# Output-store completion signalling and reuse of the two-slot result buffer at the tail of the AdaLN/FFN kernel

A Trainium2 kernel in raw Bass, reviewed for correctness before it was run.

## The reference

~~~python
import numpy as np
import jax
import jax.numpy as jnp
def _softmax(x, axis=-1):
    return jax.nn.softmax(x, axis=axis)
def _gelu(x):
    return jax.nn.gelu(x, approximate=True)
def _silu(x):
    return jax.nn.silu(x)
def _sigmoid(x):
    return jax.nn.sigmoid(x)
def _layernorm(x, axis=-1, eps=1e-05):
    m = jnp.mean(x, axis=axis, keepdims=True)
    v = jnp.var(x, axis=axis, keepdims=True)
    return (x - m) / jnp.sqrt(v + eps)
def _scatter_add(tgt, idx, src, axis=0):
    return tgt.at[idx].add(src)
def _segment_sum(src, seg, n):
    return jax.ops.segment_sum(src, seg, n)
kernel_name = 'mk_adaln_ffn_d2_seqx_r8_ce6529'
def setup_inputs(seed: int=0):
    np.random.seed(seed)
    _w = jnp.asarray
    def _rec_inputs():
        import jax
        import jax.numpy as jnp
        _rk = jax.random.key(seed)
        x = -7.109e-05 + 0.9999 * jax.random.normal(jax.random.fold_in(_rk, 1), (8, 128, 512), jnp.float32)
        _lenS = 128 - jax.random.randint(jax.random.fold_in(_rk, 7), (8,), 0, max(1, 128 // 4) + 1, jnp.int32)
        _lenS2 = 128 - jax.random.randint(jax.random.fold_in(_rk, 8), (8,), 0, max(1, 128 // 4) + 1, jnp.int32)
        itok_B_9_3973 = jax.random.randint(jax.random.fold_in(_rk, 11), (8,), 9, 3974, jnp.int32)
        condB_codebook = -0.0625 + 0.715345 * jax.random.normal(jax.random.fold_in(_rk, 12), (8,), jnp.float32)
        return (x, itok_B_9_3973, condB_codebook)
    x, itok_B_9_3973, condB_codebook = _rec_inputs()
    def _L0_cond_setup():
        import jax, jax.numpy as jnp
        import numpy as np
        from jax import lax
        B, E, T = (32, 64, 512)
        K = 5
        PAD = (K - 1) // 2
        key = jax.random.key(seed)
        k1, k2, k3 = jax.random.split(key, 3)
        x = jax.random.normal(k1, (B, E, T), dtype=jnp.float32)
        length = jax.random.randint(k2, (B,), 1, T + 1, dtype=jnp.int64)
        conv_w = jax.random.normal(k3, (1, 1, K), dtype=jnp.float32) * (1.0 / np.sqrt(K))
        return {'x': x, 'length': length, 'conv_w': conv_w}
    _L0_cond_all = _L0_cond_setup()
    _L0_cond_in = {k: v for k, v in _L0_cond_all.items() if k in ('conv_w',)}
    del _L0_cond_all
    def _L0_ffn_setup():
        import jax, jax.numpy as jnp
        import numpy as np
        EPS = 1e-05
        def _act_quant(x):
            scale = 127.0 / jnp.clip(jnp.max(jnp.abs(x), axis=-1, keepdims=True), EPS)
            xq = jnp.clip(jnp.round(x * scale), -128.0, 127.0) / scale
            return x + jax.lax.stop_gradient(xq - x)
        def _weight_quant(w):
            scale = jnp.clip(jnp.mean(jnp.abs(w)), EPS)
            wq = jnp.clip(jnp.round(w / scale), -1.0, 1.0) * scale
            return w + jax.lax.stop_gradient(wq - w)
        def _bitlinear(x, w):
            return jnp.einsum('bsh,oh->bso', _act_quant(x), _weight_quant(w))
        key = jax.random.key(seed)
        k1, k2, k3, k4 = jax.random.split(key, 4)
        B, S, H, I = (4, 256, 512, 1376)
        x = jax.random.normal(k1, (B, S, H), dtype=jnp.float32)
        w_gate = jax.random.normal(k2, (I, H), dtype=jnp.float32) * (1.0 / np.sqrt(H))
        w_up = jax.random.normal(k3, (I, H), dtype=jnp.float32) * (1.0 / np.sqrt(H))
        w_down = jax.random.normal(k4, (H, I), dtype=jnp.float32) * (1.0 / np.sqrt(I))
        return {'x': x, 'w_gate': w_gate, 'w_up': w_up, 'w_down': w_down}
    _L0_ffn_all = _L0_ffn_setup()
    _L0_ffn_in = {k: v for k, v in _L0_ffn_all.items() if k in ('w_gate', 'w_up', 'w_down')}
    del _L0_ffn_all
    def _L1_cond_setup():
        import jax, jax.numpy as jnp
        import numpy as np
        GROUP = 128
        LORA_ALPHA = 32.0
        LORA_RANK = 64
        key = jax.random.key(seed)
        k1, k2, k3, k4 = jax.random.split(key, 4)
        O, I = (512, 512)
        x = jax.random.normal(k1, (4, 256, I), dtype=jnp.float32)
        weight = jax.random.normal(k2, (O, I), dtype=jnp.float32) * 0.02
        wg = weight.reshape(O, I // GROUP, GROUP)
        scale_log = jnp.log(jnp.clip(jnp.max(jnp.abs(wg), axis=2, keepdims=True), 1e-05))
        codebook = jnp.array([-1.0, -0.25, 0.0, 1.0], dtype=jnp.float32)
        lora_A = jax.random.normal(k3, (LORA_RANK, I), dtype=jnp.float32) * 0.02
        lora_B = jax.random.normal(k4, (O, LORA_RANK), dtype=jnp.float32) * 0.02
        return {'x': x, 'weight': weight, 'scale_log': scale_log, 'codebook': codebook, 'lora_A': lora_A, 'lora_B': lora_B}
    _L1_cond_all = _L1_cond_setup()
    _L1_cond_in = {k: v for k, v in _L1_cond_all.items() if k in ('weight', 'scale_log', 'lora_A', 'lora_B')}
    del _L1_cond_all
    def _L1_ffn_setup():
        import jax, jax.numpy as jnp
        import numpy as np
        SCALING = 16.0 / 8.0
        GAMMA = 1.0
        EPS = 1e-12
        key = jax.random.key(seed)
        ks = jax.random.split(key, 8)
        B, T, H, O = (4, 256, 512, 512)
        E_tot, E_act, r = (16, 4, 8)
        return {'x': jax.random.normal(ks[0], (B, T, H), jnp.float32), 'W_base': jax.random.normal(ks[1], (O, H), jnp.float32) * 0.02, 'b_base': jax.random.normal(ks[2], (O,), jnp.float32) * 0.02, 'lora_A': jax.random.normal(ks[3], (E_tot, r, H), jnp.float32) * 0.02, 'lora_B': jax.random.normal(ks[4], (E_tot, O, r), jnp.float32) * 0.02, 'router_W': jax.random.normal(ks[5], (E_tot, H), jnp.float32) * 0.02, 'router_b': jax.random.normal(ks[6], (E_tot,), jnp.float32) * 0.02, 'domain_prior': jax.random.uniform(ks[7], (E_tot,), jnp.float32), 'active': jnp.arange(E_act, dtype=jnp.int32)}
    _L1_ffn_all = _L1_ffn_setup()
    _L1_ffn_in = {k: v for k, v in _L1_ffn_all.items() if k in ('W_base', 'b_base', 'lora_A', 'lora_B', 'router_W', 'router_b', 'domain_prior', 'active')}
    del _L1_ffn_all
    return {'x': x, 'itok_B_9_3973': itok_B_9_3973, 'condB_codebook': condB_codebook, 'L0_cond_conv_w': _L0_cond_in['conv_w'], 'L0_ffn_w_gate': _L0_ffn_in['w_gate'], 'L0_ffn_w_up': _L0_ffn_in['w_up'], 'L0_ffn_w_down': _L0_ffn_in['w_down'], 'L1_cond_weight': _L1_cond_in['weight'], 'L1_cond_scale_log': _L1_cond_in['scale_log'], 'L1_cond_lora_A': _L1_cond_in['lora_A'], 'L1_cond_lora_B': _L1_cond_in['lora_B'], 'L1_ffn_W_base': _L1_ffn_in['W_base'], 'L1_ffn_b_base': _L1_ffn_in['b_base'], 'L1_ffn_lora_A': _L1_ffn_in['lora_A'], 'L1_ffn_lora_B': _L1_ffn_in['lora_B'], 'L1_ffn_router_W': _L1_ffn_in['router_W'], 'L1_ffn_router_b': _L1_ffn_in['router_b'], 'L1_ffn_domain_prior': _L1_ffn_in['domain_prior'], 'L1_ffn_active': _L1_ffn_in['active']}
def reference(x, itok_B_9_3973, condB_codebook, L0_cond_conv_w, L0_ffn_w_gate, L0_ffn_w_up, L0_ffn_w_down, L1_cond_weight, L1_cond_scale_log, L1_cond_lora_A, L1_cond_lora_B, L1_ffn_W_base, L1_ffn_b_base, L1_ffn_lora_A, L1_ffn_lora_B, L1_ffn_router_W, L1_ffn_router_b, L1_ffn_domain_prior, L1_ffn_active):
    import jax
    import jax.numpy as jnp
    def _L0_cond_ref(x, length, conv_w):
        import jax, jax.numpy as jnp
        import numpy as np
        from jax import lax
        B, E, T = (32, 64, 512)
        K = 5
        PAD = (K - 1) // 2
        mask = (jnp.arange(T)[None, :] < length[:, None]).astype(x.dtype)
        denom = length.astype(x.dtype)[:, None]
        y = jnp.einsum('bet,bt->be', x, mask) / denom
        yc = lax.conv_general_dilated(y[:, None, :], conv_w, window_strides=(1,), padding=[(PAD, PAD)], dimension_numbers=('NCH', 'OIH', 'NCH'))[:, 0, :]
        gate = jax.nn.sigmoid(yc)
        return x * gate[:, :, None]
    def _L0_ffn_ref(x, w_gate, w_up, w_down):
        import jax, jax.numpy as jnp
        import numpy as np
        EPS = 1e-05
        def _act_quant(x):
            scale = 127.0 / jnp.clip(jnp.max(jnp.abs(x), axis=-1, keepdims=True), EPS)
            xq = jnp.clip(jnp.round(x * scale), -128.0, 127.0) / scale
            return x + jax.lax.stop_gradient(xq - x)
        def _weight_quant(w):
            scale = jnp.clip(jnp.mean(jnp.abs(w)), EPS)
            wq = jnp.clip(jnp.round(w / scale), -1.0, 1.0) * scale
            return w + jax.lax.stop_gradient(wq - w)
        def _bitlinear(x, w):
            return jnp.einsum('bsh,oh->bso', _act_quant(x), _weight_quant(w))
        gate = jax.nn.silu(_bitlinear(x, w_gate))
        up = _bitlinear(x, w_up)
        return _bitlinear(gate * up, w_down)
    def _L1_cond_ref(x, weight, scale_log, codebook, lora_A, lora_B):
        import jax, jax.numpy as jnp
        import numpy as np
        GROUP = 128
        LORA_ALPHA = 32.0
        LORA_RANK = 64
        O, I = weight.shape
        lora_delta = lora_B @ lora_A * (LORA_ALPHA / LORA_RANK)
        cb = codebook / jnp.clip(jnp.max(jnp.abs(codebook)), 1e-08)
        scale = jnp.exp(scale_log)
        wg = (weight + lora_delta).reshape(O, I // GROUP, GROUP)
        normalized = wg / scale
        thresholds = (cb[:-1] + cb[1:]) * 0.5
        idx = jnp.searchsorted(thresholds, normalized, side='left')
        quantized = cb[idx]
        w = jax.lax.stop_gradient(quantized - normalized) + normalized
        w_q = (w * scale).reshape(O, I)
        w_eff = w_q + lora_delta
        return x @ w_eff.T
    def _L1_ffn_ref(x, W_base, b_base, lora_A, lora_B, router_W, router_b, domain_prior, active):
        import jax, jax.numpy as jnp
        import numpy as np
        SCALING = 16.0 / 8.0
        GAMMA = 1.0
        EPS = 1e-12
        y = jnp.einsum('bth,oh->bto', x, W_base) + b_base
        A = lora_A[active]
        Bm = lora_B[active]
        z = jnp.einsum('bth,erh->bter', x, A)
        contribs = jnp.einsum('bter,eor->bteo', z, Bm) * SCALING
        logits = jnp.einsum('bth,eh->bte', x, router_W) + router_b
        logits = logits[..., active]
        prior = domain_prior[active]
        alpha = jax.nn.softmax(jnp.log(prior + EPS) + logits / GAMMA, axis=-1)
        return y + jnp.einsum('bteo,bte->bto', contribs, alpha)
    x = x + _L0_ffn_ref(_L0_cond_ref(x, itok_B_9_3973, L0_cond_conv_w), L0_ffn_w_gate, L0_ffn_w_up, L0_ffn_w_down)
    x = x + _L1_ffn_ref(_L1_cond_ref(x, L1_cond_weight, L1_cond_scale_log, condB_codebook, L1_cond_lora_A, L1_cond_lora_B), L1_ffn_W_base, L1_ffn_b_base, L1_ffn_lora_A, L1_ffn_lora_B, L1_ffn_router_W, L1_ffn_router_b, L1_ffn_domain_prior, L1_ffn_active)
    return x
_drawn_inputs = setup_inputs
def setup_inputs(seed=0):
    import zlib
    import numpy as np
    out = dict(_drawn_inputs(seed))
    spreads = {}
    factors = {'L0_cond_conv_w': 32.942,
     'L1_ffn_b_base': 2.863,
     'L1_ffn_lora_A': 7.843,
     'L1_ffn_lora_B': 7.832,
     'L1_ffn_router_W': 8.0,
     'L1_ffn_router_b': 8.0,
     'L1_ffn_domain_prior': 8.0}
    for name, (base, spread) in spreads.items():
        noise = np.random.default_rng([zlib.crc32(name.encode()), seed]).standard_normal(out[name].shape)
        drawn = base * np.exp(spread * noise) if base else spread * noise
        out[name] = jnp.asarray(drawn.astype(out[name].dtype))
    for name, factor in factors.items():
        out[name] = (out[name] * factor).astype(out[name].dtype)
    return out
~~~

## The kernel before

This version failed with a semaphore race:

~~~text
SemaphoreRace: DVE (I-1957) waits for semaphore $129 stored >= 16, which can be met by SP (I-77) (incremented it to 16) and also by SP (I-79) (incremented it to 32): on hardware the wait may pass after either.
~~~

Parts that the change does not touch are left out, as marked.

~~~python
from contextlib import ExitStack
import concourse.bass as bass
from concourse import mybir
F32 = mybir.dt.float32
F32R = mybir.dt.float32r
BF16 = mybir.dt.bfloat16
I16 = mybir.dt.int16
I32 = mybir.dt.int32
ALU = mybir.AluOpType
ACT = mybir.ActivationFunctionType
AX = mybir.AxisListType
P = 128
NB, E, H = 8, 128, 512
F = 1376
KH = H // P
KF = -(-F // P)
FL = F - (KF - 1) * P
CHUNKS = [(0, 464), (464, 464), (928, 448)]
NC = len(CHUNKS)
NCB = 8
NT = NCB - 1
GROUP = 128
RANK0 = 64
NE, NACT, RK = 16, 4, 8
ZC = NACT * RK
ZL = ZC + NACT
MC = H + ZL
ZS = 3 * ZC + 2
TAPS = 5
NW = float(F * H)
QMAX = 127.0
EPS = 1e-5
DOWN_PARTS = [(0, 3, P), (3, 3, P), (6, 2, P), (8, 2, P), (KF - 1, 1, FL)]
def build(nc, x, length, codebook, conv_w, w_gate_t, w_up_t, w_down_t, cond_w, scale_log,
          lora0_a, lora0_b_t, w_base_t, b_base, lora1_a, lora1_b_t, router_w, router_b, prior,
          active, out):
    with ExitStack() as ctx:
        def sb(name, shape, dt=F32):
            return ctx.enter_context(nc.sbuf_tensor(name, shape, dt))
        def sem(name):
            return ctx.enter_context(nc.semaphore(name))
        bank = [ctx.enter_context(nc.psum_tensor(f"bank{i}", [P, 512], F32)) for i in range(8)]
        bank_hT = [bank[0][:].bitcast(BF16), bank[1][:].bitcast(BF16)]
        bank_down = bank[2]
        bank_xT = bank[3][:].bitcast(BF16)
        bank_zl = bank[3]
        bank_g = [bank[4], bank[6]]
        bank_u = [bank[5], bank[7]]
        xs = sb("xs", [P, NB, H])
        raw = [sb("raw_gate_down", [P, KF * H]), sb("raw_up", [P, KH * F])]
        raw_gate = raw[0][:, 0:KH * F].rearrange("p (k f) -> p k f", k=KH)
        raw_up = raw[1][:, :].rearrange("p (k f) -> p k f", k=KH)
        raw_down = raw[0][:, :].rearrange("p (j h) -> p j h", j=KF)
        cond = sb("cond", [P, KH, H])
        wcat = sb("wcat", [P, KH, MC])
        lora = [sb("lora_a_xq_i", [P, H]), sb("lora_bt_xq_b", [P, H])]
        lora_a, lora_bt = lora[0][0:RANK0, :], lora[1][0:RANK0, :]
        slog = sb("slog", [P, KH, KH])
        cb = sb("cb", [P, NCB])
        cw = sb("cw", [P, TAPS])
        len_i = sb("len_i", [P, NB], I32)
        act_i = sb("act_i", [P, NACT], I32)
        l1a = sb("l1a", [NE * RK, H])
        l1b = sb("l1b", [NE * RK, H])
        rw = sb("rw", [NE, H])
        pr = sb("pr", [NE, 2])
        bb = sb("bb", [1, H])
        t_iota = sb("t_iota", [P, H])
        diff = sb("diff", [P, P])
        pick = sb("pick", [P, NACT, RK])
        part = sb("part", [P, 1])
        ident = sb("ident", [P, P])
        ident_b = sb("ident_b", [P, P], BF16)
        ones = sb("ones", [P, P])
        bias_rows = sb("bias_rows", [1, ZS])
        low_row = sb("low_row", [P, 1])
        sign_row = sb("sign_row", [P, 1])
        tmp_row = sb("tmp_row", [P, 1])
        cbm = sb("cbm", [P, 4])
        cbn = sb("cbn", [P, NCB])
        th = sb("th", [P, NT])
        step = sb("step", [P, NT])
        step_h = sb("step_h", [P, NT], F32R)
        step_l = sb("step_l", [P, NT])
        diag_h = sb("diag_h", [P, NB, P], F32R)
        diag_l = sb("diag_l", [P, NT, P], F32R)
        scl = sb("scl", [P, KH, KH])
        scl_inv = sb("scl_inv", [P, KH, KH])
        delta = sb("delta", [P, KH, H])
        fr = sb("fr", [P, 4, KH * H], F32R)
        mask = [fr[:, i, :].rearrange("p (k h) -> p k h", k=KH) for i in range(4)]
        x1t_h = fr[:, 0:2, :].rearrange("p a (b k e) -> p (a b) k e", b=4, k=KH)
        x1t_l = fr[:, 2:4, :].rearrange("p a (b k e) -> p (a b) k e", b=4, k=KH)
        junk = sb("junk", [P, H])
        act_f = sb("act_f", [P, NACT])
        act_n = sb("act_n", [P, NACT])
        act8 = sb("act8", [P, NACT])
        sel_er = sb("sel_er", [P, ZS])
        sel_e = sb("sel_e", [NE, NACT])
        pr_bc = sb("pr_bc", [NE, 2, P])
        log_prior = sb("log_prior", [P, NACT])
        eps12 = sb("eps12", [P, 1])
        b_full = junk[0:ZS, :]
        b_high = sb("b_high", [ZS, H], F32R)
        b_stack = sb("b_stack", [ZS, H], F32R)
        len_f = sb("len_f", [P, NB])
        len_r = sb("len_r", [P, NB])
        ysum = sb("ysum", [P, NB])
        ymean = sb("ymean", [P, NB])
        band = sb("band", [P, P])
        band_t = sb("band_t", [P, P])
        yexp = sb("yexp", [P, NB])
        gate = sb("gate", [P, NB])
        rmax = sb("rmax", [P, NB])
        arow = sb("arow", [P, NB])
        qx = sb("qx", [P, NB])
        s_g = sb("s_g", [P, NB])
        s_u = sb("s_u", [P, NB])
        wsum = sb("wsum", [P, 3, len(DOWN_PARTS)])
        wtot = sb("wtot", [P, 3])
        wscale = sb("wscale", [P, 3])
        winv = sb("winv", [P, 3])
        w127 = sb("w127", [P, 3])
        tern_g = sb("tern_g", [P, KH, F], BF16)
        tern_u = sb("tern_u", [P, KH, F], BF16)
        tern_d = sb("tern_d", [P, KF, H], BF16)
        junk_a = tern_d[:].rearrange("p j h -> p (j h)")[:, 0:4 * H]
        tern_i = sb("tern_i", [P, 2, KH * CHUNKS[0][1]], I16)
        xq_i = lora[0][:].bitcast(I16).rearrange("p (i h) -> p i h", i=2)
        xq_b = lora[1][:].bitcast(BF16).rearrange("p (i h) -> p i h", i=2)
        xq_t = l1a[:].bitcast(BF16).rearrange("p (i k e) -> p i k e", i=2, k=KH)
        cond_flat = cond[:].rearrange("p k h -> p (k h)")
        silu = cond_flat[:, 0:2 * CHUNKS[0][1]].rearrange("p (i f) -> p i f", i=2)
        res = cond_flat[:, 2 * H:4 * H].rearrange("p (i h) -> p i h", i=2)
        hbuf = [raw[1][:, i * F:(i + 1) * F] for i in range(2)]
        h_i = raw[1][:, 2 * F:3 * F].bitcast(I16).rearrange("p (i f) -> p i f", i=2)
        h_b = raw[1][:, 3 * F:4 * F].bitcast(BF16).rearrange("p (i f) -> p i f", i=2)
        hmax = sb("hmax", [P, 2, NC])
        hred = sb("hred", [P, NB])
        harow = sb("harow", [P, NB])
        hrec = sb("hrec", [P, NB])
        hq = sb("hq", [P, NB])
        s_d = sb("s_d", [P, NB])
        h_t = delta[:].rearrange("p k h -> p (k h)")[:, 0:KF * P].bitcast(BF16)\
            .rearrange("p (i j e) -> p i j e", i=2, j=KF)
        m_h = sb("m_h", [P, KH, MC], F32R)
        m_l = sb("m_l", [P, KH, MC], F32R)
        wcat_flat = wcat[:].rearrange("p k c -> p (k c)")
        zstack = wcat_flat[:, 0:NB * ZS].rearrange("p (b c) -> p b c", b=NB)
        zl = wcat_flat[:, NB * ZS:NB * (ZS + ZL)].rearrange("p (b c) -> p b c", b=NB)
        zz = wcat_flat[:, NB * (ZS + ZL):NB * (ZS + ZL + ZC)].rearrange("p (b c) -> p b c", b=NB)
        lg = sb("lg", [P, NB, NACT])
        lmax = sb("lmax", [P, NB])
        ex = sb("ex", [P, NB, NACT])
        esum = sb("esum", [P, NB])
        alpha = sb("alpha", [P, NB, NACT])
        zz_h = diag_l[:].rearrange("p t c -> p (t c)")[:, 0:NB * ZC].rearrange("p (b c) -> p b c", b=NB)
        zt = diag_h[0:ZS, :, :]
        ld_cond, ld_lora, ld_slog, ld_cb = sem("ld_cond"), sem("ld_lora"), sem("ld_slog"), sem("ld_cb")
        ld_act, ld_conv, ld_exp, ld_wbase = sem("ld_act"), sem("ld_conv"), sem("ld_exp"), sem("ld_wbase")
        ld_x = [sem(f"ld_x{b}") for b in range(NB)]
        ld_gate = [sem(f"ld_gate{k}") for k in range(KH)]
        ld_up = [sem(f"ld_up{k}") for k in range(KH)]
        ld_down = [sem(f"ld_down{i}") for i in range(len(DOWN_PARTS))]
        stored = sem("stored")
        iota_done = sem("iota_done")
        ident_done = sem("ident_done")
        eps_done = sem("eps_done")
        delta_ps = sem("delta_ps")
        delta_done = sem("delta_done")
        scl_done = sem("scl_done")
        diag_done = sem("diag_done")
        sel_done = sem("sel_done")
        sel_ps = sem("sel_ps")
        sel_read = sem("sel_read")
        b_ps = sem("b_ps")
        b_done = sem("b_done")
        lp_done = sem("lp_done")
        mask_done = sem("mask_done")
        mask_used = sem("mask_used")
        weff_done = sem("weff_done")
        band_done = sem("band_done")
        conv_ps = sem("conv_ps")
        yexp_done = sem("yexp_done")
        wsum_done = [sem("gsum_done"), sem("usum_done"), sem("dsum_done")]
        wtot_ps = sem("wtot_ps")
        wtot_read = sem("wtot_read")
        winv_done = sem("winv_done")
        tern_int = sem("tern_int")
        tern_out = sem("tern_out")
        fold_ps = sem("fold_ps")
        folds_ps = sem("folds_ps")
        mh_done = sem("mh_done")
        ml_done = sem("ml_done")
        xq_done = sem("xq_done")
        xt_ps = sem("xt_ps")
        xt_done = sem("xt_done")
        gu_ps = sem("gu_ps")
        silu_done = sem("silu_done")
        hmul_done = sem("hmul_done")
        hscale_done = sem("hscale_done")
        hint_done = sem("hint_done")
        hb_done = sem("hb_done")
        ht_ps = sem("ht_ps")
        ht_done = sem("ht_done")
        down_ps = sem("down_ps")
        x1_done = sem("x1_done")
        x1t_ps = sem("x1t_ps")
        x1h_done = sem("x1h_done")
        x1l_done = sem("x1l_done")
        zl_ps = sem("zl_ps")
        zl_done = sem("zl_done")
        lmax_done = sem("lmax_done")
        ex_done = sem("ex_done")
        zs_done = sem("zs_done")
        zt_ps = sem("zt_ps")
        zt_done = sem("zt_done")
        y_ps = sem("y_ps")
        res_done = sem("res_done")
        dve_chain = sem("dve_chain")
        def chunk_no(b, c):
            return NC * b + c
        block = ctx.enter_context(nc.Block())
        @block.sync
        def _(sp):
            cond_v = cond_w.rearrange("(k p) h -> p k h", p=P)
            sp.dma_start(cond[:], cond_v).then_inc(ld_cond, 16)
            for b in range(2):
                sp.dma_start(xs[:, b, :], x[b]).then_inc(ld_x[b], 16)
            gate_v = w_gate_t.rearrange("(k p) f -> p k f", p=P)
            up_v = w_up_t.rearrange("(k p) f -> p k f", p=P)
            for k in range(KH):
                sp.dma_start(raw_gate[:, k, :], gate_v[:, k, :]).then_inc(ld_gate[k], 16)
            for b in range(2, NB):
                sp.dma_start(xs[:, b, :], x[b]).then_inc(ld_x[b], 16)
            sp.dma_start(wcat[:, :, 0:H], w_base_t.rearrange("(k p) c -> p k c", p=P)).then_inc(ld_wbase, 16)
            for k in range(KH):
                sp.dma_start(raw_up[:, k, :], up_v[:, k, :]).then_inc(ld_up[k], 16)
            sp.wait_ge(tern_out, NC)
            for i, (j0, n, rows) in enumerate(DOWN_PARTS):
                src = w_down_t[j0 * P:j0 * P + (n - 1) * P + rows, :].rearrange("(j p) h -> p j h", p=rows)
                sp.dma_start(raw_down[0:rows, j0:j0 + n, :], src).then_inc(ld_down[i], 16)
            for b in range(NB):
                sp.wait_ge(res_done, b + 1)
                sp.dma_start(out[b], res[:, b % 2, :]).then_inc(stored, 16)
            sp.wait_ge(stored, 16 * NB)
        @block.gpsimd
        def _(pool):
            pool.iota(diff[:], [[-1, P]], 0, 1, allow_small_or_imprecise_dtypes=True).then_inc(iota_done, 1)
            pool.iota(pick[:], [[0, NACT], [-1, RK]], 0, 1, allow_small_or_imprecise_dtypes=True).then_inc(iota_done, 1)
            pool.iota(part[:], [[0, 1]], 0, 1, allow_small_or_imprecise_dtypes=True).then_inc(iota_done, 1)
            pool.memset(sel_er[:], 0.0).then_inc(iota_done, 1)
            pool.iota(t_iota[:], [[1, H]], 0, 0, allow_small_or_imprecise_dtypes=True).then_inc(iota_done, 1)
            pool.memset(ones[:], 1.0).then_inc(iota_done, 1)
            pool.memset(bias_rows[:, 0:3 * ZC], 0.0).then_inc(iota_done, 1)
            pool.memset(bias_rows[:, 3 * ZC:ZS], 1.0).then_inc(iota_done, 1)
        @block.scalar
        def _(act):
            act.dma_start(lora_bt, lora0_b_t).then_inc(ld_lora, 16)
            act.dma_start(lora_a, lora0_a).then_inc(ld_lora, 16)
            act.dma_start(cb[:], codebook.partition_broadcast(P)).then_inc(ld_cb, 16)
            act.dma_start(slog[:], scale_log.rearrange("(k p) g one -> p k (g one)", p=P)).then_inc(ld_slog, 16)
            act.dma_start(act_i[:], active.partition_broadcast(P)).then_inc(ld_act, 16)
            act.dma_start(cw[:], conv_w.partition_broadcast(P)).then_inc(ld_conv, 16)
            act.dma_start(len_i[:], length.partition_broadcast(P)).then_inc(ld_conv, 16)
            act.dma_start(l1a[:], lora1_a).then_inc(ld_exp, 16)
            act.dma_start(l1b[:], lora1_b_t).then_inc(ld_exp, 16)
            act.dma_start(rw[:], router_w).then_inc(ld_exp, 16)
            act.dma_start(pr[:, 0:1], prior).then_inc(ld_exp, 16)
            act.dma_start(pr[:, 1:2], router_b).then_inc(ld_exp, 16)
            act.dma_start(bb[:], b_base).then_inc(ld_exp, 16)
            act.wait_ge(ld_slog, 16)
            act.activation(scl[:], slog[:], ACT.Exp).then_inc(scl_done, 1)
            for k in range(KH):
                act.wait_ge(delta_ps, k + 1)
                act.activation(delta[:, k, :], bank[4 + k % 2][:], ACT.Copy, scale=0.5).then_inc(delta_done, 1)
            def weight_sum(i, k, src, rows=P):
                n = src.shape[1] * (src.shape[2] if len(src.shape) > 2 else 1)
                dst = junk_a[0:rows, 0:n]
                if k > 0:
                    act.wait_ge(wsum_done[i], k)
                elif i > 0:
                    act.wait_ge(wsum_done[i - 1], KH)
                if len(src.shape) > 2:
                    dst = dst.rearrange("p (j h) -> p j h", j=src.shape[1])
                act.activation(dst, src, ACT.Abs, accum_out=wsum[0:rows, i, k:k + 1]).then_inc(wsum_done[i], 1)
            act.wait_ge(eps_done, 1)
            for k in range(KH):
                act.wait_ge(ld_gate[k], 16)
                weight_sum(0, k, raw_gate[:, k, :])
            act.wait_ge(conv_ps, 1)
            act.activation(yexp[:], bank[4][:, 0:NB], ACT.Exp, scale=-1.0).then_inc(yexp_done, 1)
            act.wait_ge(sel_read, 2)
            act.activation(log_prior[:], lg[:, 0, :], ACT.Ln, bias=eps12[:, 0:1]).then_inc(lp_done, 1)
            for k in range(KH):
                act.wait_ge(ld_up[k], 16)
                weight_sum(1, k, raw_up[:, k, :])
            for k in range(KH):
                act.wait_ge(fold_ps, k + 1)
                act.activation(m_h[:, k, 0:H], bank[k][:], ACT.Copy).then_inc(mh_done, 1)
            act.wait_ge(folds_ps, 1)
            act.activation(m_h[:, :, H:MC], bank[6][:, 0:KH * ZL].rearrange("p (k c) -> p k c", k=KH),
                           ACT.Copy).then_inc(mh_done, 1)
            def silu_chunk(b, c):
                n = chunk_no(b, c)
                w = CHUNKS[c][1]
                act.wait_ge(gu_ps, n + 1)
                if n >= 2:
                    act.wait_ge(hmul_done, n - 1)
                act.activation(silu[:, n % 2, 0:w], bank_g[n % 2][:, 0:w], ACT.Silu,
                               scale=s_g[:, b:b + 1]).then_inc(silu_done, 1)
            def hidden_round(b):
                act.wait_ge(hscale_done, b + 1)
                if b >= 2:
                    act.wait_ge(hb_done, b - 1)
                act.activation(h_i[:, b % 2, :], hbuf[b % 2], ACT.Copy,
                               scale=hq[:, b:b + 1]).then_inc(hint_done, 1)
            def hidden_evacuate(b):
                for half, (j0, j1) in enumerate(((0, 6), (6, KF - 1))):
                    act.wait_ge(ht_ps, 2 * b + half + 1)
                    if b >= 2 and half == 0:
                        act.wait_ge(down_ps, b - 1)
                    src = bank_hT[half]
                    if half == 1:
                        act.activation(h_t[0:FL, b % 2, KF - 1, :], src[0:FL, (j1 - j0) * P:(j1 - j0 + 1) * P],
                                       ACT.Copy).then_inc(ht_done, 1)
                    act.activation(h_t[:, b % 2, j0:j1, :],
                                   src[:, 0:(j1 - j0) * P].rearrange("p (j e) -> p j e", e=P),
                                   ACT.Copy).then_inc(ht_done, 1)
            def x1_high(b):
                act.wait_ge(x1t_ps, b + 1)
                act.activation(x1t_h[:, b, :, :], bank_down[:].rearrange("p (k e) -> p k e", k=KH),
                               ACT.Copy).then_inc(x1h_done, 1)
            for b in range(NB + 2):
                if b < NB:
                    silu_chunk(b, 0)
                if b >= 2:
                    x1_high(b - 2)
                if b == 0:
                    for i, (j0, n, rows) in enumerate(DOWN_PARTS):
                        act.wait_ge(ld_down[i], 16)
                        weight_sum(2, i, raw_down[0:rows, j0:j0 + n, :], rows)
                if b < NB:
                    silu_chunk(b, 1)
                if 1 <= b <= NB:
                    hidden_evacuate(b - 1)
                if b < NB:
                    silu_chunk(b, 2)
                    hidden_round(b)
            act.wait_ge(lmax_done, 1)
            act.activation(ex[:], lg[:], ACT.Exp).then_inc(ex_done, 1)
            for i in range(2):
                act.wait_ge(zt_ps, i + 1)
                act.activation(zt[:, 4 * i:4 * i + 4, :], bank[i][0:ZS, :].rearrange("p (b e) -> p b e", b=4),
                               ACT.Copy).then_inc(zt_done, 1)
        @block.tensor
        def _(pe):
            pe.wait_ge(ld_lora, 32)
            for k in range(KH):
                if k >= 2:
                    pe.wait_ge(delta_done, k - 1)
                pe.matmul(bank[4 + k % 2][:], lora_bt[:, k * P:(k + 1) * P], lora_a,
                          start=True, stop=True).then_inc(delta_ps, 1)
            pe.wait_ge(sel_done, 1)
            pe.wait_ge(ld_exp, 96)
            for k in range(KH):
                pe.matmul(bank[6][:, k * ZL:k * ZL + ZC], l1a[:, k * P:(k + 1) * P], sel_er[:, 0:ZC],
                          start=True, stop=True)
                pe.matmul(bank[6][:, k * ZL + ZC:(k + 1) * ZL], rw[:, k * P:(k + 1) * P], sel_e[:],
                          start=True, stop=True)
            for i in range(2):
                mm = pe.matmul(bank[6][:, KH * ZL + i * NACT:KH * ZL + (i + 1) * NACT], pr_bc[:, i, :],
                               sel_e[:], start=True, stop=True)
            mm.then_inc(sel_ps, 1)
            pe.wait_ge(iota_done, 8)
            pe.matmul(bank[7][0:ZS, :], sel_er[:], l1b[:], start=True, stop=False)
            pe.matmul(bank[7][0:ZS, :], bias_rows[:], bb[:], start=False, stop=True).then_inc(b_ps, 1)
            pe.wait_ge(diag_done, 2)
            for t in range(NT):
                pe.wait_ge(mask_done, t + 1)
                for k in range(KH):
                    pe.matmul(bank[k][:], diag_h[:, t, :], mask[t % 4][:, k, :], start=(t == 0), stop=False)
                for k in range(KH):
                    mm = pe.matmul(bank[k][:], diag_l[:, t, :], mask[t % 4][:, k, :], start=False,
                                   stop=(t == NT - 1))
                mm.then_inc(mask_used, 1)
            pe.wait_ge(band_done, 2)
            pe.wait_ge(delta_done, KH)
            pe.matmul(bank[4][:, 0:NB], band[:], ymean[:], start=True, stop=True).then_inc(conv_ps, 1)
            def weight_total(i, dst, parts):
                pe.wait_ge(wsum_done[i], parts)
                pe.matmul(dst, ones[:], wsum[:, i, 0:parts], start=True, stop=True).then_inc(wtot_ps, 1)
            weight_total(0, bank[5][:, 0:4], KH)
            pe.wait_ge(weff_done, KH)
            pe.wait_ge(ld_wbase, 16)
            pe.wait_ge(sel_read, 3)
# ... lines 397 to 535 left out
        def _(dve):
# ... lines 537 to 638 left out
                link(dve.tensor_scalar(s_u[:, b0:b1], arow[:, b0:b1], w127[:, 1:2], None, ALU.mult))
            def x_quantise(b):
                link(dve.tensor_scalar(xq_i[:, b % 2, :], xs[:, b, :], gate[:, b:b + 1], qx[:, b:b + 1],
                                       ALU.mult, ALU.mult))
                if b >= 2:
                    dve.wait_ge(xt_ps, b - 1)
                dve.tensor_copy(xq_b[:, b % 2, :], xq_i[:, b % 2, :]).then_inc(xq_done, 1)
            x_scales(0, 2)
            x_quantise(0)
            x_quantise(1)
            dve.wait_ge(iota_done, 3)
            dve.tensor_scalar(low_row[:], part[:], float(2 * ZC), None, ALU.is_ge)
            link(dve.tensor_scalar(tmp_row[:], part[:], float(3 * ZC), None, ALU.is_equal))
            link(dve.tensor_tensor(low_row[:], low_row[:], tmp_row[:], ALU.subtract))
            link(dve.tensor_scalar(sign_row[:], low_row[:], -2.0, 1.0, ALU.mult, ALU.add))
            link(dve.tensor_scalar(tmp_row[:], part[:], float(3 * ZC), 1.0, ALU.is_lt, ALU.add))
            dve.wait_ge(b_ps, 1)
            link(dve.tensor_scalar(b_full[:], bank[7][0:ZS, :], tmp_row[0:ZS, :], None, ALU.mult))
            link(dve.tensor_copy(b_high[:], b_full[:]))
            link(dve.tensor_scalar(b_full[:], b_full[:], low_row[0:ZS, :], None, ALU.mult))
            dve.scalar_tensor_tensor(b_stack[:], b_high[:].bitcast(F32), sign_row[0:ZS, :], b_full[:],
                                     ALU.mult, ALU.add).then_inc(b_done, 1)
            dve.wait_ge(lp_done, 1)
            link(dve.tensor_tensor(log_prior[:], log_prior[:], lg[:, 1, :], ALU.add))
            def weight_scale(i, src):
                dve.wait_ge(wtot_ps, i + 1)
                dve.tensor_reduce(wtot[:, i:i + 1], src, AX.X, ALU.add).then_inc(wtot_read, 1)
                dve.wait_ge(wtot_read, i + 1)
                link(dve.tensor_scalar(wscale[:, i:i + 1], wtot[:, i:i + 1], 1.0 / NW, EPS, ALU.mult, ALU.max))
                dve.tensor_scalar(w127[:, i:i + 1], wscale[:, i:i + 1], 1.0 / QMAX, None, ALU.mult)
                link(dve.reciprocal(winv[:, i:i + 1], wscale[:, i:i + 1]))
            tern_no = [0]
            def ternary(i, dst, src, rows=P):
                n = src.shape[1] * src.shape[2]
                tmp = tern_i[0:rows, tern_no[0] % 2, 0:n].rearrange("p (k f) -> p k f", k=src.shape[1])
                link(dve.tensor_scalar(tmp, src, winv[0:rows, i:i + 1], None, ALU.mult))
                dve.tensor_scalar(dst, tmp, 1.0, -1.0, ALU.min, ALU.max).then_inc(tern_out, 1)
                tern_no[0] += 1
            weight_scale(0, bank[5][:, 0:4])
            for f0, w in CHUNKS:
                ternary(0, tern_g[:, :, f0:f0 + w], raw_gate[:, :, f0:f0 + w])
            def m_low(k):
                dve.wait_ge(mh_done, k + 1)
                if k < KH:
                    dst, src, high = m_l[:, k, 0:H], bank[k][:], m_h[:, k, 0:H]
                else:
                    src = bank[6][:, 0:KH * ZL].rearrange("p (k c) -> p k c", k=KH)
                    dst, high = m_l[:, :, H:MC], m_h[:, :, H:MC]
                dve.tensor_tensor(dst, src, high.bitcast(F32), ALU.subtract).then_inc(ml_done, 1)
            for k in range(KH + 1):
                m_low(k)
            weight_scale(1, bank[5][:, 4:8])
            x_dequant(0, 2)
            for f0, w in CHUNKS:
                ternary(1, tern_u[:, :, f0:f0 + w], raw_up[:, :, f0:f0 + w])
            def x_evacuate(b):
                dve.wait_ge(xt_ps, b + 1)
                if b >= 2:
                    dve.wait_ge(gu_ps, NC * (b - 1))
                dve.tensor_copy(xq_t[:, b % 2, :, :], bank_xT[:, 0:H].rearrange("p (k e) -> p k e", k=KH))\
                    .then_inc(xt_done, 1)
            def hidden_chunk(b, c):
                n = chunk_no(b, c)
                f0, w = CHUNKS[c]
                dve.wait_ge(silu_done, n + 1)
                if c == 0 and b >= 2:
                    dve.wait_ge(hint_done, b - 1)
                if n == 0:
                    dve.wait_ge(tern_out, 2 * NC)
                hs = hbuf[b % 2][:, f0:f0 + w]
                dve.tensor_tensor(hs, bank_u[n % 2][:, 0:w], silu[:, n % 2, 0:w], ALU.mult)\
                    .then_inc(hmul_done, 1)
                dve.wait_ge(hmul_done, n + 1)
                link(dve.tensor_reduce(hmax[:, b % 2, c:c + 1], hs, AX.X, ALU.max, apply_absolute_value=True))
            def hidden_scale(b):
                o = slice(b, b + 1)
                link(dve.tensor_reduce(hred[:, o], hmax[:, b % 2, :], AX.X, ALU.max))
                link(dve.tensor_scalar(harow[:, o], hred[:, o], s_u[:, o], EPS, ALU.mult, ALU.max))
                link(dve.reciprocal(hrec[:, o], harow[:, o]))
                dve.tensor_scalar(hq[:, o], hrec[:, o], QMAX, s_u[:, o], ALU.mult, ALU.mult)\
                    .then_inc(hscale_done, 1)
            def hidden_bf16(b):
                dve.wait_ge(hint_done, b + 1)
                if b >= 2:
                    dve.wait_ge(ht_ps, 2 * (b - 1))
                dve.tensor_copy(h_b[:, b % 2, :], h_i[:, b % 2, :]).then_inc(hb_done, 1)
            def residual(b):
                o = slice(b, b + 1)
                link(dve.tensor_scalar(s_d[:, o], harow[:, o], w127[:, 2:3], None, ALU.mult))
                dve.wait_ge(down_ps, b + 1)
                dve.scalar_tensor_tensor(xs[:, b, :], bank_down[:], s_d[:, o], xs[:, b, :],
                                         ALU.mult, ALU.add).then_inc(x1_done, 1)
            def x1_low(b):
                dve.wait_ge(x1h_done, b + 1)
                dve.tensor_tensor(x1t_l[:, b, :, :], bank_down[:].rearrange("p (k e) -> p k e", k=KH),
                                  x1t_h[:, b, :, :].bitcast(F32), ALU.subtract).then_inc(x1l_done, 1)
            def zl_copy(b):
                dve.wait_ge(zl_ps, b + 1)
                dve.tensor_copy(zl[:, b, :], bank_zl[:, 0:ZL]).then_inc(zl_done, 1)
            x_evacuate(0)
            for b in range(NB + 2):
                if b < NB:
                    hidden_chunk(b, 0)
                if 1 <= b <= NB:
                    hidden_bf16(b - 1)
                if b == 1:
                    weight_scale(2, bank_zl[:, 0:len(DOWN_PARTS)])
                    for j0, n, rows in DOWN_PARTS:
                        ternary(2, tern_d[0:rows, j0:j0 + n, :], raw_down[0:rows, j0:j0 + n, :], rows)
                if b >= 2:
                    x1_low(b - 2)
                if b < NB:
                    hidden_chunk(b, 1)
                if b >= 2:
                    zl_copy(b - 2)
                if b + 1 < NB:
                    x_evacuate(b + 1)
                if b < NB:
                    hidden_chunk(b, 2)
                    hidden_scale(b)
                if 1 <= b <= NB:
                    residual(b - 1)
                if b + 2 < NB:
                    if b % 2 == 0:
                        x_scales(b + 2, b + 4)
                        x_dequant(b + 2, b + 4)
                    x_quantise(b + 2)
            dve.wait_ge(zl_done, NB)
            link(dve.tensor_tensor(lg[:], zl[:, :, ZC:ZL], log_prior[:].unsqueeze(1).broadcast_to([P, NB, NACT]),
                                   ALU.add))
            link(dve.tensor_reduce(lmax[:], lg[:], AX.X, ALU.max))
            dve.tensor_tensor(lg[:], lg[:], lmax[:].unsqueeze(2).broadcast_to([P, NB, NACT]),
                              ALU.subtract).then_inc(lmax_done, 1)
            dve.wait_ge(ex_done, 1)
            link(dve.tensor_reduce(esum[:], ex[:], AX.X, ALU.add))
            link(dve.reciprocal(esum[:], esum[:]))
            link(dve.tensor_tensor(alpha[:], ex[:], esum[:].unsqueeze(2).broadcast_to([P, NB, NACT]), ALU.mult))
            for a in range(NACT):
                ins = dve.tensor_tensor(zz[:, :, a * RK:(a + 1) * RK], zl[:, :, a * RK:(a + 1) * RK],
                                        alpha[:, :, a:a + 1].broadcast_to([P, NB, RK]), ALU.mult)
            link(ins)
            link(dve.tensor_copy(zz_h[:], zz[:]))
            dve.memset(zstack[:, :, 3 * ZC:ZS], 1.0)
            high = zz_h[:].bitcast(F32)
            dve.tensor_copy(zstack[:, :, 0:ZC], high)
            dve.tensor_copy(zstack[:, :, 2 * ZC:3 * ZC], high)
            dve.tensor_tensor(zstack[:, :, ZC:2 * ZC], zz[:], high, ALU.subtract).then_inc(zs_done, 1)
            for b in range(NB):
                dve.wait_ge(y_ps, b + 1)
                if b >= 2:
                    dve.wait_ge(stored, 16 * (b - 1))
                dve.tensor_tensor(res[:, b % 2, :], bank[4 + b % 4][:], xs[:, b, :], ALU.add)\
                    .then_inc(res_done, 1)
def kernel(x, itok_B_9_3973, condB_codebook, L0_cond_conv_w, L0_ffn_w_gate, L0_ffn_w_up, L0_ffn_w_down,
           L1_cond_weight, L1_cond_scale_log, L1_cond_lora_A, L1_cond_lora_B, L1_ffn_W_base, L1_ffn_b_base,
           L1_ffn_lora_A, L1_ffn_lora_B, L1_ffn_router_W, L1_ffn_router_b, L1_ffn_domain_prior, L1_ffn_active):
    import numpy as np
    import concourse.bacc as bacc
    from concourse.bass_utils import run_bass_kernel_spmd
    n = np.asarray
    layout = {
        "x": n(x),
        "length": n(itok_B_9_3973),
        "codebook": n(condB_codebook),
        "conv_w": n(L0_cond_conv_w).reshape(TAPS),
        "w_gate_t": n(L0_ffn_w_gate).T,
        "w_up_t": n(L0_ffn_w_up).T,
        "w_down_t": n(L0_ffn_w_down).T,
        "cond_w": n(L1_cond_weight),
        "scale_log": n(L1_cond_scale_log),
        "lora0_a": n(L1_cond_lora_A),
        "lora0_b_t": n(L1_cond_lora_B).T,
        "w_base_t": n(L1_ffn_W_base).T,
        "b_base": n(L1_ffn_b_base).reshape(1, H),
        "lora1_a": n(L1_ffn_lora_A).reshape(NE * RK, H),
        "lora1_b_t": n(L1_ffn_lora_B).transpose(0, 2, 1).reshape(NE * RK, H),
        "router_w": n(L1_ffn_router_W),
        "router_b": n(L1_ffn_router_b).reshape(NE, 1),
        "prior": n(L1_ffn_domain_prior).reshape(NE, 1),
        "active": n(L1_ffn_active),
    }
    nc = bacc.Bacc("TRN2", target_bir_lowering=False, num_devices=1)
    arrays, args = {}, {}
    for name, a in layout.items():
        a = np.ascontiguousarray(a)
        arrays[f"in_{name}"] = a
        args[name] = nc.dram_tensor(f"in_{name}", a.shape, mybir.dt.from_np(a.dtype), kind="ExternalInput").ap()
    args["out"] = nc.dram_tensor("out_x", (NB, E, H), F32, kind="ExternalOutput").ap()
    build(nc, **args)
    r = run_bass_kernel_spmd(nc, [arrays], core_ids=[0])
    return r.results[0]["out_x"]
~~~

## The change

The kernel writes eight output tiles through a result buffer with two slots, and the Vector engine must not refill a slot before its previous store has left. The change gives each slot its own completion semaphore, `stored_even` and `stored_odd`, so that a wait refers only to stores from that slot. The Vector engine waits for the right count of its slot's stores, and the sync engine drains both semaphores at the end.

~~~diff
--- before.py
+++ after.py
@@ -161,9 +161,9 @@
         ld_x = [sem(f"ld_x{b}") for b in range(NB)]
         ld_gate = [sem(f"ld_gate{k}") for k in range(KH)]
         ld_up = [sem(f"ld_up{k}") for k in range(KH)]
         ld_down = [sem(f"ld_down{i}") for i in range(len(DOWN_PARTS))]
-        stored = sem("stored")
+        stored = [sem("stored_even"), sem("stored_odd")]
         iota_done = sem("iota_done")
         ident_done = sem("ident_done")
         eps_done = sem("eps_done")
         delta_ps = sem("delta_ps")
@@ -241,10 +241,11 @@
                 src = w_down_t[j0 * P:j0 * P + (n - 1) * P + rows, :].rearrange("(j p) h -> p j h", p=rows)
                 sp.dma_start(raw_down[0:rows, j0:j0 + n, :], src).then_inc(ld_down[i], 16)
             for b in range(NB):
                 sp.wait_ge(res_done, b + 1)
-                sp.dma_start(out[b], res[:, b % 2, :]).then_inc(stored, 16)
-            sp.wait_ge(stored, 16 * NB)
+                sp.dma_start(out[b], res[:, b % 2, :]).then_inc(stored[b % 2], 16)
+            for i in range(2):
+                sp.wait_ge(stored[i], 16 * (NB // 2))
         @block.gpsimd
         def _(pool):
             pool.iota(diff[:], [[-1, P]], 0, 1, allow_small_or_imprecise_dtypes=True).then_inc(iota_done, 1)
             pool.iota(pick[:], [[0, NACT], [-1, RK]], 0, 1, allow_small_or_imprecise_dtypes=True).then_inc(iota_done, 1)
@@ -785,9 +786,9 @@
             dve.tensor_tensor(zstack[:, :, ZC:2 * ZC], zz[:], high, ALU.subtract).then_inc(zs_done, 1)
             for b in range(NB):
                 dve.wait_ge(y_ps, b + 1)
                 if b >= 2:
-                    dve.wait_ge(stored, 16 * (b - 1))
+                    dve.wait_ge(stored[b % 2], 16 * (b // 2))
                 dve.tensor_tensor(res[:, b % 2, :], bank[4 + b % 4][:], xs[:, b, :], ALU.add)\
                     .then_inc(res_done, 1)
 def kernel(x, itok_B_9_3973, condB_codebook, L0_cond_conv_w, L0_ffn_w_gate, L0_ffn_w_up, L0_ffn_w_down,
            L1_cond_weight, L1_cond_scale_log, L1_cond_lora_A, L1_cond_lora_B, L1_ffn_W_base, L1_ffn_b_base,
~~~

## The check

The check is the build for the chip, then a run in the instruction-level simulator with its race detector on. The run must end, and the outputs must be finite and agree with the reference within bounds. The ways it can end:

A. it passes
B. a data race: two accesses to the same memory (SBUF, PSUM or DRAM) that nothing orders, a PSUM bank conflict among them
C. a semaphore race: a wait that different increments can meet, or an increment or clear that is not ordered with a wait and can change what the wait sees
D. deadlock or hang: instructions wait on each other for ever, whether the build finds the cycle, the simulator stops, or the run times out
E. NaN or inf turns up in an output or on the way
F. wrong values: finite, but they differ from the reference by more than the check allows
G. a read of memory that was never written or still holds another tile's data, or an access out of bounds
H. the build refuses the kernel: no space, an operand or instruction that the hardware rules do not allow, or a check of the builder such as low-precision accumulation
I. the chip stops the program with an error

## The review, before the run

**Result buffer, in the order of risk.** DVE writes `res[:, b % 2, :]` and signals `res_done`. SP waits `res_done >= b + 1`, then issues the store, which adds 16 to `stored[b % 2]`. DVE refills a slot from b = 2 on, after `dve.wait_ge(stored[b % 2], 16 * (b // 2))`.

Counts, trip by trip:
- Slot 0 gets stores 0, 2, 4, 6, taking `stored[0]` to 16, 32, 48, 64. DVE waits at b = 2, 4, 6 for 16, 32, 48, so each wait needs exactly the stores up to b - 2.
- Slot 1 gets stores 1, 3, 5, 7. DVE waits at b = 3, 5, 7 for 16, 32, 48, and the same holds.
- The final loop waits for `16 * (NB // 2)` = 64 on each semaphore, which is all four stores of each slot.

**Can another increment meet a wait?** In the old version stores 0 and 1 were in flight together on one semaphore, so 16 could be made of parts of both. The Trainium skill's page "DMA: Bandwidth & Descriptors" describes this: a store's 16 comes from engines that finish independently, so each in-flight slot needs its own semaphore.

Now store 2 is issued only after `res_done >= 3`. That increment belongs to the DVE add at b = 2, which stands behind the wait for `stored[0] >= 16`. So store 2 cannot touch `stored[0]` before that wait has passed. The same chain orders store b + 2 behind the wait for store b in both slots, so at most one store per semaphore is in flight.

**res_done.** Only DVE increments it, in order, and SP waits for 1 to 8. DVE may run one tile ahead, but the increments of an in-order engine stay ordered. Other counters such as `y_ps` use the same form and drew no complaint in the earlier report.

**Deadlock.** DVE at b = 2 needs store 0, which needs only `res_done >= 1`. SP blocks at `res_done >= 3` only after issuing stores 0 and 1. No cycle appears. PE's reuse of `bank[4 + b % 4]` from b = 4 should wait on `res_done`. That code is not shown, but it is unchanged.

**Aliasing.** `res` is columns 1024 to 2047 of `cond_flat`, and `silu` is columns 0 to 927, so they do not overlap. The `xs[:, b, :]` read in the final add was written by `residual`. Later chained waits (`zl_done`, then several `link` calls) put it well before the final loop.

**Semaphore budget.** About 86 are declared after the split, against the 256 on the core, of which some are reserved. The old `stored` was $129 and comes after 29 load semaphores, so numbering ends well below the limit. Every shown use of `stored` is indexed.

**Other shared load semaphores.** `ld_lora` is waited at 32 for two loads and `ld_exp` at 96 for six. Both are full totals. Gate, up, down and x loads have one semaphore per transfer.

**Numerics, not touched here.** The shown scales agree with the reference. The hidden scale is `harow = max(hred * s_u, EPS)`. The LoRA factor 2 comes from `tmp_row`. `b_stack` and `zstack` form the products high-high, low-high and high-low plus the two bias rows. The reported race stopped the earlier run before its outputs could be compared, so values are unproven.

The main numerical doubt is `searchsorted` on a randomly drawn codebook, whose thresholds need not be sorted. The kernel uses seven threshold masks. These reproduce the binary search only if `th` was turned into effective thresholds by minima and maxima in the omitted DVE part. Rounding flips in the int16 conversions are a smaller doubt.

**Least trust.** The changed synchronisation closes fully. What remains is the unseen code: the threshold preparation, and PE's wait before it rewrites banks 4 to 7 for tiles 4 to 7. Those late tiles may not have been exercised before, since the reported wait is the one for tile 2.

Chances: A 0.70, B 0.06, C 0.05, D 0.02, E 0.02, F 0.12, G 0.01, H 0.01, I 0.01.

Forecast: A

## The result

The version passed the check.

## Why

The pair of versions decides most of this. The version before failed on `stored`, this one passed, and the diff touches only that semaphore, its increments and its waits.

**Where the old wait was loose.** The tool named `stored >= 16`. In the old code `16 * (b - 1)` equals 16 only at b = 2. Each store adds 16 from zero, so the increment to 16 is the store of tile 0 and the increment to 32 is the store of tile 1. SP issues tile 1's store on `res_done >= 2`, without waiting for tile 0's store to land. DVE's add for tile 1, which increments `res_done`, comes before the b = 2 wait in program order, so both stores could be pending there. The b = 3 wait, `stored >= 32`, had the same form with the stores of tiles 1 and 2. No separate report for it is shown.

**What orders the slots now.** Even stores (0, 2, 4, 6) bring `stored[0]` to 16, 32, 48 and 64, and odd stores do the same for `stored[1]`. DVE waits with `dve.wait_ge(stored[b % 2], 16 * (b // 2))`: 16 at b = 2 and 3, 32 at b = 4 and 5, 48 at b = 6 and 7. Each value is reached exactly by the store of tile b - 2.

The next increment of the same semaphore comes from the store of tile b. SP issues it only after `sp.wait_ge(res_done, b + 1)`, and DVE gives that increment with the add that stands behind the wait in question. So at most one store per semaphore is in flight, and no second increment can meet a wait. The same chain keeps the DVE write to `res[:, b % 2, :]` behind the store that read the slot.

**The end.** `sp.wait_ge(stored[i], 16 * (NB // 2))` asks for 64 on each semaphore, which is four stores of 16. The last store of each slot supplies it, and nothing increments afterwards.

**Slips that would have broken it (not run).**
- Keeping `16 * (b - 1)` on the split semaphores would hang at b = 3. In code order, DVE's wait for 32 on the odd semaphore stands before its add for tile 3, and SP's `res_done >= 4` stands before the store of tile 3. Only tile 1 has then raised the odd semaphore, to 16, so DVE waits for a store that SP holds back until DVE's add.
- A count one store too low, `16 * (b // 2 - 1)`, gives 0 at b = 2. DVE could then overwrite slot 0 while tile 0's store still reads it.
- Leaving `16 * NB` on each semaphore at the end would ask for 128 where 64 is the most.

**Neighbouring memory.** `res` takes columns 1024 to 2047 of `cond_flat` and `silu` takes 0 to 927, so they do not share columns. By declaration the kernel has 88 semaphores after the split, under the 256 on the core, of which some are reserved.

**What is not settled.** The pass covers the threshold masks, the int16 rounding and PE's reuse of `bank[4 + b % 4]` as a whole, but the lines that prepare the thresholds and guard those banks are left out, so why they hold cannot be shown. How far the values lie inside the bounds is not shown either.

## On a chip

The pass leaves a chip run open (not run). The Trainium skill's page "DMA: Bandwidth & Descriptors" supports the split: in one trn2 test program, stale reads went away once each in-flight buffer had its own semaphore. The chip's activation tables are piecewise cubic fits with their own error, by the skill's "ScalarE: Activation LUTs", and nothing shown says how near that brings the output or the rounding steps to the bounds.

## The review in hindsight

The forecast was right. The deciding step was "store 2 cannot touch `stored[0]` before that wait has passed". It follows the next increment of the semaphore back through `res_done >= 3` to the DVE add that stands behind the wait. That answers the tool's complaint directly, where checking that the counts add up would not have: the old version's totals also added up.

The numerical doubt about the thresholds and the doubt about banks 4 to 7 rested on lines left out, and the pass closed both for the inputs checked, without showing how. The semaphore total was slightly off: the review says "About 86", and the declarations give 88. This changes nothing here.

## What to carry to other kernels

When several DMAs that can be in flight together increment one semaphore, a wait for a middle value can be met by the wrong one or by parts of several, so give each buffer slot its own semaphore. Then recompute every wait, the final drain included, because each semaphore now counts only its own slot's transfers. For each wait on a slot's semaphore, find the next increment of that semaphore and check that its transfer cannot be issued until the wait has passed or the transfers that the wait counts have landed.
